# A change to a kernel

A Trainium2 kernel in raw Bass. Each change is traced through the code before it is run; then its result is given, and at the end why.

## The inputs

From the reference program:

~~~python
kernel_name = 'mk_vit_tower_d1_tok_img256_r4_ccaee5'
~~~

The reference program's inputs, by name, type and shape:

~~~text
x: float32 [4, 64, 56, 56]
L0_tok_w1: float32 [192, 64]
L0_tok_b1: float32 [192]
L0_tok_w2: float32 [64, 64]
L0_tok_b2: float32 [64]
L0_tok_pos_emb: float32 [7, 7]
L0_attn_Wq: float32 [64, 64]
L0_attn_Wk: float32 [64, 64]
L0_attn_Wv: float32 [64, 64]
L0_ffn_Wr: float32 [64, 8]
L0_ffn_br: float32 [8]
L0_ffn_W1: float32 [8, 64, 128]
L0_ffn_b1: float32 [8, 128]
L0_ffn_W2: float32 [8, 128, 64]
L0_ffn_b2: float32 [8, 64]
L0_ffn_gamma: float32 [64]
L0_ffn_beta: float32 [64]
~~~

## The kernel

This version passes the check below. Parts that the changes do not touch are left out, as marked.

~~~python
import math
import numpy as np
import concourse.bass as bass
from concourse import mybir
from contextlib import ExitStack
F32 = mybir.dt.float32
F16 = mybir.dt.float16
BF16 = mybir.dt.bfloat16
I32 = mybir.dt.int32
LOW = F16
ALU = mybir.AluOpType
ACT = mybir.ActivationFunctionType
AX = mybir.AxisListType
B, C, HT = 4, 64, 56
WS, NH = 4, 8
WT = WS * WS
NTOK = HT * HT
NW = HT // WS
NPAIR = NW * NW // 2
TILES = -(-NTOK // 128)
UT = 5
UPB = TILES // UT
UNITS = B * UPB
UP = UT * 4
UC = UP * WT
UTOK = UT * 128
HF = UTOK // 2
NE, NF = 8, 128
EPS = 1e-5
RW = HT + 2
RAWW = 6 + HT * RW + 2
KC = 512
NKC = 3
UPRIGHT = 12
REST = NTOK - 128 * UPRIGHT - KC * NKC
CAPACITY = float(math.ceil(B * NTOK * 1.25 / NE))
HEAD_ROWS = 20
C_ID, C_REP, C_HEAD, C_BLOCK, C_EDGE = 0, 128, 256, 264, 272
C_RANK = C_EDGE + TILES * WT
C_DIAG = C_RANK + NE
C_END = C_DIAG + B
# ... lines 42 to 68 left out
W_END = 595
X_W1, X_W2, X_B2, X_B1, X_B2T = 0, NF, NF + C, NF + 2 * C, NF + 2 * C + 1
X_END = NF + 2 * C + 2
def vit_tower(nc, x, wts, Wq, Wk, Wv, Wr, br, experts, gamma, beta, cst, out, tok):
    ctx = ExitStack()
    with ctx:
        def sb(name, shape, dt=F32):
            return ctx.enter_context(nc.sbuf_tensor(name, shape, dt))
        def sem(name):
            return ctx.enter_context(nc.semaphore(name))
        two = ctx.enter_context(nc.psum_tensor("banks34", [128, 1024], F32))
        bank = [two[:, 512 * (i - 3):512 * (i - 3) + 512] if i in (3, 4) else ctx.enter_context(nc.psum_tensor(f"bank{i}", [128, 512], F32)) for i in range(8)]
# ... lines 81 to 83 left out
        xv = sb("xv", [128, B * TILES, C])
        xt = sb("xt", [128, B * TILES * 128], F16)
# ... lines 86 to 100 left out
        def cut(n, dt=F32):
            words = n if dt in (F32, I32) else -(-n // 2)
            a = scr[:, at[0]:at[0] + words]
            at[0] += words
            assert at[0] <= 22300, at[0]
            return a if dt == F32 else a.bitcast(dt)
# ... lines 107 to 123 left out
        GROUP = 5
        NP = 2 * GROUP
        GROUPS = TILES // GROUP
        un = cut(UTOK)
        p32 = [cut(UTOK) for _ in range(NP)]
        qh = [cut(UTOK, F16) for _ in range(3)]
        ql = [cut(UTOK, F16) for _ in range(3)]
# ... lines 131 to 157 left out
        sc = sb("sc", [128, 4])
# ... lines 159 to 162 left out
        S = {n: sem(n) for n in (
# ... lines 164 to 187 left out
            "win_scores_ready",
            "scores_max_ready",
            "scores_shifted",
            "win_exp_ready",
            "probs_transposed",
            "probs_t_copied",
            "win_out_ready",
            "win_out_picked",
            "win_out_transposed",
            "win_out_t_copied",
            "projection_ready",
            "residual_ready",
            "variance_ready",
            "root_ready",
            "tokens_normed",
            "tokens_transposed",
            "tokens_t_copied",
            "window_phase_done",
            "glob_weights_centred",
            "glob_products_ready",
            "product_max_ready",
            "product_part_ready",
            "job_computed",
            "job_used",
            "query_high",
            "maxima_ready",
            "energies_ready",
            "exp_ready",
            "step_added",
            "sums_copied",
            "expert_input_ready",
            "expert_input_transposed",
            "expert_input_t_copied",
            "router_step_vector",
            "router_step_tensor",
            "logits_shifted",
            "router_exp_ready",
# ... lines 225 to 241 left out
            def __init__(self, eng, name):
                self.eng, self.sem, self.n = eng, S[name], 0
            def __call__(self, ins, lag=0, meanwhile=None):
                self.n += 1
                ins.then_inc(self.sem, 1)
                if meanwhile:
                    meanwhile()
                if self.n > lag:
                    self.eng.wait_ge(self.sem, self.n - lag)
            def mark(self, ins):
                self.n += 1
                ins.then_inc(self.sem, 1)
                return self.n
            def done(self, n):
                self.eng.wait_ge(self.sem, n)
        def halves(ap):
            return ap.rearrange("p (n q) -> p n q", q=WT)
        def bc(ap, shape):
            return ap.to_broadcast(shape)
        def tk(ap, c=C):
            return ap.rearrange("p (t c) -> p t c", c=c)
        def unit_tiles(u):
            return slice(u * UT, u * UT + UT)
        PAIRS = UT * NKC
        LEAD = 5
        def global_order():
            queue = [(i, n) for i in range(1, UNITS) for n in range(PAIRS)]
            def pairs(n):
                got = []
                for _ in range(min(n, len(queue))):
                    i, k = queue.pop(0)
                    got.append(("M", i, k))
                    if k == PAIRS - 1:
                        got.append(("L", i, 0))
                return got
            work = [("Q", 0, 0), ("Q", 0, 1)] + [("M", 0, n) for n in range(PAIRS)] + [("L", 0, 0)]
            work += [("Q", 1, 0), ("Q", 1, 1), ("T", 0, 0), ("T", 0, 1)]
            for g in range(UNITS * GROUPS):
                j, r = divmod(g, GROUPS)
                steps = [GROUP * r + k for k in range(GROUP)]
                work += [("E", j, k) for k in steps]
                if r == GROUPS - 1 and j + 1 < UNITS:
                    work += [("T", j + 1, 0), ("T", j + 1, 1)]
                work += [("V", j, steps[0])]
                if r == 0 and j >= 1:
                    work += [("F", j - 1, 0)]
                work += [("V", j, steps[1])]
                work += pairs(3)
                work += [("V", j, k) for k in steps[2:]]
                if g < LEAD:
                    work += pairs(1)
                if r == 2 and j + 2 < UNITS:
                    work += [("Q", j + 2, 0), ("Q", j + 2, 1)]
            return work + [("F", UNITS - 1, 0)]
        global_work = global_order()
        WRITES = {"E": 2, "M": 2, "L": 1, "Q": 1, "T": 1, "F": 1, "V": 0}
        STEP_NS = {"E": 136, "V": 270, "M": 222, "Q": 138, "T": 40, "F": 112, "L": 120}
        LAST_NS = {"E": 136, "V": 270, "M": 4, "Q": 276, "T": 140, "F": 1005, "L": 100}
        DONE_NS = {"E": 300, "V": 432, "M": 386, "Q": 300, "T": 220, "F": 275, "L": 200}
        TURN_NS = 95
        HANDOVER_NS = 56
        def norm_ns(i, n):
            r, k = divmod(n, GROUP)
            if i == 0:
                return 0
            if r == 1:
                return (715, 525, 525, 521, 120)[k]
            return {(2, GROUP - 1): 690, (3, GROUP - 1): 800}.get((r, k), 0)
        def bank_order():
            free = {k: 0 for k in (0, 1, 2, 3, 5, 6, 7)}
            pe, act, dve, last, choice = 0, 0, 0, "E", {}
            exp_end, step_end, sums, shifted = {}, {}, {}, {}
            for kind, i, n in global_work:
                wait = 0
                if kind == "V":
                    wait = max(exp_end[i, n], sums.get(i - 1, 0) if n == 0 else 0)
                elif kind == "E" and n == 0:
                    wait = shifted[i]
                    if i >= 1:
                        act = max(act, step_end[i - 1, TILES - 1] + 100) + 910
                        sums[i - 1] = act + HANDOVER_NS
                elif kind == "F" and i < UNITS - 1:
                    wait = sums[i]
                for part in range(max(WRITES[kind], 1)):
                    if kind == "V":
                        ready = wait
                    elif (kind, n) == ("T", 1):
                        k = choice[kind, i, 0, 0]
                        ready = 0
                    else:
                        k = min(free, key=lambda z: (free[z], z))
                        if (kind, i) == ("F", UNITS - 1):
                            k = 5
                        ready = max(wait, free[k])
                    if kind == "M" and part == 1:
                        pe = max(pe, ready)
                    else:
                        pe = max(pe + (STEP_NS[kind] if kind == last else STEP_NS[kind] + TURN_NS), ready) + LAST_NS[kind]
                    last, done = kind, pe + DONE_NS[kind]
                    if kind == "V":
                        step_end[i, n] = done
                        dve += norm_ns(i, n)
                        continue
                    choice[kind, i, n, part] = k
                    start = max(dve, done + 40)
                    if kind == "E":
                        g = i * TILES + n
                        start = max(act, done + 108, step_end[divmod(g - NP, TILES)] + 80 if g >= NP else 0)
                        act, end = start + 410, start + 530
                        exp_end[i, n] = end + HANDOVER_NS
# ... lines 352 to 367 left out
        job_of, njobs = {}, 0
        for kind, i, n in global_work:
# ... lines 370 to 372 left out
        STAGES = 8
        def unit_of(it, stage):
            u = it - stage
            return u if 0 <= u < UNITS else None
        def bands_needed(u):
            b, s_ = u // UPB, u % UPB
            return NW * b + min(NW, -(-UP * (s_ + 1) // (NW // 2)))
        def band_rows(u):
            s_ = u % UPB
            return list(range(8 * UT * s_ // NW, min(NW, 8 * UT * (s_ + 1) // NW)))
        def band(b, a_):
            return (out[b].rearrange("(a i b j) c -> a b i (j c)", a=NW, i=WS, b=NW)[a_],
                    tok[b].rearrange("(n i j) c -> n i (j c)", i=WS, j=WS)[a_ * NW:(a_ + 1) * NW])
        def out_bank(kind, i, n, part=0):
            return bank[bank_of[kind, i, n, part]]
        @block.sync
        def _(sp):
            def load_x(b):
                head = HEAD_ROWS if b == 0 else 0
                image = []
                for hf in range(2):
                    off = 4 * (1 - hf)
                    image.append(raw[b % 2][64 * hf:64 * hf + 64, off:off + HT * RW].rearrange("p (r c) -> p r c", c=RW))
                    if head:
                        sp.dma_start(image[hf][:, 0:head, 0:HT], x[b, :, 2:2 + head, :]).then_inc(S["image_head_loaded"], 16)
                for hf, im in enumerate(image):
                    sp.dma_start(im[:, head:HT - 2, 0:HT], x[b, :, 2 + head:HT, :]).then_inc(S[f"image_loaded{b % 2}"], 16)
                    sp.dma_start(im[:, HT - 2:HT, 0:HT], x[b, :, 0:2, :]).then_inc(S[f"image_loaded{b % 2}"], 16)
            sp.dma_start(wt[:, :], wts).then_inc(S["win_weights_loaded"], 16)
            load_x(0)
            load_x(1)
            for d, s in ((wq2, Wq), (wk2, Wk), (wv2, Wv)):
                for hf in range(2):
                    sp.dma_start(d[:, 64 * hf:64 * hf + 64], s).then_inc(S["glob_weights_loaded"], 16)
            sp.dma_start(wr[:, :], Wr).then_inc(S["glob_weights_loaded"], 16)
            sp.dma_start(brr[:, :], br.to_broadcast([B, NE])).then_inc(S["glob_weights_loaded"], 16)
            sp.dma_start(gar[:, :], gamma.to_broadcast([128, C])).then_inc(S["glob_weights_loaded"], 16)
            sp.dma_start(ber[:, :], beta.to_broadcast([128, C])).then_inc(S["glob_weights_loaded"], 16)
            for b in range(2, B):
                sp.wait_ge(S["band_ordered"], NW * (b - 1))
                load_x(b)
            sp.wait_ge(S["window_phase_done"], 1)
            sp.wait_ge(S["expert_chosen"], 2)
            for b in range(B):
                for k in range(2):
                    e = sp.value_load(chosen_at[b:b + 1, k:k + 1], min_val=0, max_val=NE - 1)
                    sp.dma_start(chosen[:, 2 * b + k, :], experts[bass.ds(e, 1)].rearrange("e p c -> p (e c)")).then_inc(S[f"expert_loaded{b}"], 16)
            def bands(u):
                sp.wait_ge(S[f"tokens_out{u % 2}"], 16 * (u // 2 + 1))
                for a_ in band_rows(u)[0::2 if u == UNITS - 1 else 1]:
                    dst, src = band(u // UPB, a_)
                    sp.dma_start(dst, src).then_inc(S["out_stored"], 16)
            for u in range(UNITS):
                sp.wait_ge(S["out_ready"], u + 1)
                dst = tok[u // UPB].rearrange("(t p) c -> p t c", p=128)[:, u % UPB * UT:u % UPB * UT + UT, :]
                sp.dma_start(dst, yo[u % 2]).then_inc(S[f"tokens_out{u % 2}"], 16)
                if 1 <= u < UNITS - 1:
                    bands(u - 1)
            bands(UNITS - 1)
            sp.wait_ge(S["out_stored"], 16 * B * NW)
        NW1 = 16
        NW2 = 16 * (6 + 4)
# ... lines 435 to 448 left out
            def wrap(b, r0=0, r1=HT):
                if r1 < HT:
                    g.wait_ge(S["image_head_loaded"], 32)
                else:
                    g.wait_ge(S[f"image_loaded{b % 2}"], 64 * (b // 2 + 1))
                rows = raw[b % 2][64:128, 0:HT * RW].rearrange("p (r c) -> p r c", c=RW)
                ch(g.tensor_copy(rows[:, r0:r1, HT:HT + 2], rows[:, r0:r1, 0:2]))
            def order(b, wi):
                band = raw[b % 2][:, 6 + wi * WS * RW:6 + (wi + 1) * WS * RW].rearrange("p (i c) -> p i c", c=RW)
                src = band[:, :, 0:56].rearrange("p i (m q) -> p m i q", q=8)[:, :, :, 0:4]
                at0 = b * UPB * UC + wi * (NW // 2) * WT
                dst = xw[:, at0:at0 + (NW // 2) * WT].rearrange("p (m i q) -> p m i q", i=WS, q=WS)
                g.tensor_copy(dst, src).then_inc(S["band_ordered"], 1)
                g.wait_ge(S["band_ordered"], NW * b + wi + 1)
            def s_shift(u):
                g.wait_ge(S["scores_max_ready"], 2 * u + 2)
                s = s1.rearrange("p (n k) -> p n k", k=WT)
                g.tensor_tensor(s, s, bc(mx.rearrange("p (n o) -> p n o", o=1), [128, UT * NH, WT]), ALU.subtract).then_inc(S["scores_shifted"], 1)
                g.wait_ge(S["scores_shifted"], u + 1)
# ... lines 468 to 483 left out
            def root(n, stats):
                var, y = (stats[:, k * UT:(k + 1) * UT] for k in (3, 4))
                g.wait_ge(S["variance_ready"], n + 1)
                g.tensor_tensor(y, var, nhalf[:, :], ALU.pow).then_inc(S["root_ready"], 1)
# ... lines 488 to 513 left out
            def add_beta(i):
                g.wait_ge(S["expert_input_ready"], i + 1)
                hu = h[:, unit_tiles(i), :]
                ch(g.tensor_tensor(hu, hu, bc(ber[:, :].rearrange("p (o c) -> p o c", o=1), [128, UT, C]), ALU.add))
# ... lines 518 to 525 left out
            def out_rest(u):
                g.wait_ge(S["out_normed"], u + 1)
                y3 = tk(y2[u % 2])
                ch(g.tensor_tensor(y3, y3, bc(gar[:, :].rearrange("p (o c) -> p o c", o=1), [128, UT, C]), ALU.mult))
                if u >= 2:
                    g.wait_ge(S[f"tokens_out{u % 2}"], 16 * (u // 2))
                g.tensor_tensor(yo[u % 2], y3, h[:, unit_tiles(u), :], ALU.add).then_inc(S["out_ready"], 1)
                g.wait_ge(S["out_ready"], u + 1)
# ... lines 534 to 538 left out
        def _(a):
# ... lines 540 to 544 left out
            def out_t_copy(u):
                a.wait_ge(S["win_out_transposed"], u + 1)
                if u >= 1:
                    a.wait_ge(S["projection_ready"], u)
                a.activation(ots, bank[7][:, 0:384], ACT.Copy).then_inc(S["win_out_t_copied"], 1)
            def place_queries(u):
                a.wait_ge(S["queries_projected"], u + 1)
                if u >= 2:
                    a.wait_ge(S["win_scores_ready"], u - 1)
                for hf in range(2):
                    r = slice(64 * hf, 64 * hf + 64)
                    a.activation(qb[u % 2][r, :, 16 * hf:16 * hf + 16], halves(bank[0][r, 0:UC]), ACT.Identity,
                                 bias=bqs[r, :], scale=float(1 / math.sqrt(C / NH))).then_inc(S["queries_placed"], 1)
            def probs_t_copy(u):
                a.wait_ge(S["probs_transposed"], u + 1)
                if u >= 1:
                    a.wait_ge(S["win_out_ready"], u)
                a.activation(pts.rearrange("p n (w k) -> p n w k", k=WT)[:, :, 0::2, :],
                             two[:, 0:UTOK].rearrange("p (n w k) -> p n w k", w=2, k=WT), ACT.Copy).then_inc(S["probs_t_copied"], 1)
            def bias_keys(u):
                a.wait_ge(S["keys_projected"], u + 1)
                if u >= 1:
                    a.wait_ge(S["key_head_masked"], 8 * u)
                a.activation(kk, bank[1][:, 0:UC], ACT.Identity, bias=bkc).then_inc(S["keys_biased"], 1)
            def win_exp(u):
                a.wait_ge(S["scores_shifted"], u + 1)
                if u >= 1:
                    a.wait_ge(S["probs_transposed"], u)
                a.activation(pn, s1, ACT.Exp).then_inc(S["win_exp_ready"], 1)
            def tokens_t_copy(u):
                a.wait_ge(S["tokens_transposed"], u + 1)
                a.activation(xt[:, u * UTOK:(u + 1) * UTOK], bank[2][:, :].bitcast(F16)[:, 0:UTOK], ACT.Copy).then_inc(S["tokens_t_copied"], 1)
            def place_values(u):
                a.wait_ge(S["values_repeated"], u + 1)
                if u >= 2:
                    a.wait_ge(S["win_out_ready"], u - 1)
                for q in range(4):
                    r = slice(32 * q, 32 * q + 32)
                    a.activation(vb[u % 2][r, :, 16 * q:16 * q + 16].rearrange("p (i n) c -> p i n c", i=2),
                                 two[r, :].rearrange("p (i n) -> p i n", i=2)[:, :, 0:UC].rearrange("p i (n c) -> p i n c", c=16), ACT.Copy).then_inc(S["values_placed"], 1)
            def copy_values(u):
                a.wait_ge(S["values_projected"], u + 1)
                if u >= 1:
                    a.wait_ge(S["values_repeated"], u)
                for odd in range(2):
                    r = slice(64 * odd, 64 * odd + 64)
                    a.activation(v2[r].rearrange("p (n k c) -> p n k c", k=2, c=8)[:, :, odd, :],
                                 bank[2][r, 0:UC].rearrange("p (n c) -> p n c", c=8), ACT.Copy).then_inc(S["values_copied"], 1)
            a.wait_ge(S["buffers_zeroed"], 1)
            a.wait_ge(S["setup_done"], 1)
            a.activation(an[0:C, :], ones[0:C, :], ACT.Copy, scale=bvc).then_inc(S["value_bias_ready"], 1)
            for it in range(UNITS + STAGES):
                for stage, work in ((3, win_exp), (7, tokens_t_copy), (1, bias_keys), (2, place_values), (1, copy_values),
# ... lines 598 to 603 left out
            def q_high(i, hf):
                if i >= 3 and hf == 0:
                    a.wait_ge(S["energies_ready"], 2 * TILES * (i - 2))
                a.wait_ge(S["job_computed"], job_of["Q", i, hf, 0] + 1)
                a.activation(qh[i % 3][:, HF * hf:HF * hf + HF], out_bank("Q", i, hf)[:, 0:HF], ACT.Copy).then_inc(S["query_high"], 1)
            def unnorm(i):
                a.wait_ge(S["step_added"], (i + 1) * TILES)
                if i >= 1:
                    a.wait_ge(S["job_computed"], job_of["F", i - 1, 0, 0] + 1)
                for hf in range(2):
                    r = slice(64 * hf, 64 * hf + 64)
                    a.activation(un[r, HF * hf:HF * hf + HF], bank[4][r, 0:HF], ACT.Copy).then_inc(S["sums_copied"], 1)
            def exponentials(i, k):
                g = i * TILES + k
                if k == 0 and i >= 1:
                    unnorm(i - 1)
                if g >= NP:
                    a.wait_ge(S["step_added"], g - NP + 1)
                for hf in range(2):
                    a.wait_ge(S["energies_ready"], 2 * g + hf + 1)
                    a.activation(p32[g % NP][:, HF * hf:HF * hf + HF], out_bank("E", i, k, hf)[:, 0:HF], ACT.Exp, scale=sc[:, 1:2]).then_inc(S["exp_ready"], 1)
            for kind, i, n in global_work:
                if kind == "Q":
                    q_high(i, n)
                elif kind == "E":
                    exponentials(i, n)
            unnorm(UNITS - 1)
            for j, (src, dst, n) in enumerate(((3, 4, NE), (3, 4, NE), (17, 18, 2))):
                a.wait_ge(S["logits_shifted"], j + 1)
                a.activation(rt[0:B, 8 * dst:8 * dst + n], rt[0:B, 8 * src:8 * src + n], ACT.Exp).then_inc(S["router_exp_ready"], 1)
            a.activation(gelu1, nhalf[:, 0:1], ACT.Gelu).then_inc(S["gelu_loaded"], 1)
            def input_t_copy(u):
                a.wait_ge(S["expert_input_transposed"], u + 1)
                if u >= 2:
                    a.wait_ge(S["hidden_sums_ready"], 4 * (u - 1))
                a.activation(xt3[u % 2], bank[0][:, 0:HF], ACT.Copy).then_inc(S["expert_input_t_copied"], 1)
            def hidden(u):
                if u >= 2:
                    a.wait_ge(S["expert_sums_ready"], u - 1)
                for k in range(2):
                    for side in range(2):
                        n = 2 * k + side
                        a.wait_ge(S["hidden_sums_ready"], 4 * u + n + 1)
                        bk_ = 2 * (u // UPB) + k
                        a.activation(hs[u % 2][k][:, HF * side:HF * side + HF], bank[2 + n][:, 0:HF], ACT.Gelu, bias=chosen[:, bk_, X_B1:X_B1 + 1])\
                            .then_inc(S["hidden_ready"], 1)
            def sums_copy(u):
                a.wait_ge(S["expert_sums_ready"], u + 1)
                a.wait_ge(S["second_weights_ready"], 3 * (u // UPB) + 3)
                if u >= 2:
                    a.wait_ge(S["expert_out_ready"], u - 1)
                a.activation(ys[u % 2], bank[1][:, 0:HF], ACT.Identity, bias=b2t[:, 2 * (u // UPB) + 1:2 * (u // UPB) + 2]).then_inc(S["expert_sums_copied"], 1)
            input_t_copy(0)
            for u in range(UNITS):
# ... lines 658 to 669 left out
        def _(t):
# ... lines 671 to 674 left out
            t.wait_ge(S["value_bias_ready"], 1)
            t.matmul(bank[7][:, 0:C], an[0:C, :], w2b[0:C, 0:C], start=True, stop=True).then_inc(S["value_bias_projected"], 1)
            def keys(u):
                t.wait_ge(S["band_ordered"], bands_needed(u))
                if u >= 1:
                    t.wait_ge(S["keys_biased"], u)
                t.matmul(bank[1][:, 0:UC], wkb, xw[:, u * UC:(u + 1) * UC], start=True, stop=True).then_inc(S["keys_projected"], 1)
            def queries(u):
                if u >= 3:
                    t.wait_ge(S["win_out_picked"], u - 2)
                t.matmul(bank[0][:, 0:UC], wqb, xw[:, u * UC:(u + 1) * UC], start=True, stop=True).then_inc(S["queries_projected"], 1)
            def values_of_unit(u):
                if u >= 1:
                    t.wait_ge(S["values_copied"], 2 * u)
                if u >= 6:
                    t.wait_ge(S["tokens_t_copied"], u - 5)
                for j in range(UT):
                    for odd in range(2):
                        l = t.matmul(bank[2][64 * odd:64 * odd + 64, C * j:C * j + C], xw[:, u * UC + 64 * j:u * UC + 64 * j + 64],
                                     wvb[:, C * odd:C * odd + C], start=True, stop=True)
                l.then_inc(S["values_projected"], 1)
            def repeat_values(u):
                t.wait_ge(S["values_copied"], 2 * u + 2)
                if u >= 2:
                    t.wait_ge(S["probs_t_copied"], u - 1)
                if u >= 1:
                    t.wait_ge(S["values_placed"], 4 * u)
                for j in range(4):
                    for q in range(4):
                        at = C_REP + 32 * j
                        l = t.matmul(bank[3 + j // 2][32 * q:32 * q + 32, j % 2 * 160:j % 2 * 160 + 160].rearrange("p (n c) -> p n c", c=16),
                                     cs[:, at:at + 32], v2.rearrange("p (n c) -> p n c", c=C)[:, :, 16 * q:16 * q + 16], start=True, stop=True)
                l.then_inc(S["values_repeated"], 1)
            def scores(u):
                t.wait_ge(S["queries_placed"], 2 * u + 2)
                t.wait_ge(S["key_head_masked"], 8 * u + 8)
                if u >= 1:
                    t.wait_ge(S["scores_max_ready"], 2 * u - 1)
                for p in range(UP):
                    tt, q = p // 4, p % 4
                    l = t.matmul(bank[5 + tt // 4][32 * q:32 * q + 32, tt % 4 * 128:tt % 4 * 128 + 128],
                                 qb[u % 2][:, p, :], km[:, p, :, :], start=True, stop=True)
                l.then_inc(S["win_scores_ready"], 1)
            def probs_turn(u):
                t.wait_ge(S["win_exp_ready"], u + 1)
                if u >= 1:
                    t.wait_ge(S["probs_t_copied"], u)
                t.wait_ge(S["values_placed"], 4 * min(u + 2, UNITS))
                for i in range(UT):
                    l = t.transpose(bank[3 + i // 4][:, i % 4 * 128:i % 4 * 128 + 128], pn[:, i * 128:i * 128 + 128], ident)
                l.then_inc(S["probs_transposed"], 1)
# ... lines 726 to 738 left out
            def out_turn(u):
                t.wait_ge(S["win_out_picked"], u + 1)
                t.wait_ge(S["residual_ready"], u + 1)
                for j in range(3):
                    l = t.transpose(bank[7][:, 128 * j:128 * j + 128], o[:, 128 * j:128 * j + 128], ident)
                l.then_inc(S["win_out_transposed"], 1)
            def project(u):
                t.wait_ge(S["win_out_t_copied"], u + 1)
                for j in range(3):
                    l = t.matmul(bank[7][:, 128 * j:128 * j + 128], ots[:, 128 * j:128 * j + 128], w2b, start=True, stop=True)
                l.then_inc(S["projection_ready"], 1)
            def tokens_turn(u):
                t.wait_ge(S["tokens_normed"], u + 1)
                t.wait_ge(S["values_copied"], 2 * min(u + 6, UNITS))
                if u >= 1:
# ... lines 754 to 762 left out
            for it in range(UNITS + STAGES):
# ... lines 764 to 768 left out
                if it == UNITS + 1:
                    t.wait_ge(S["glob_weights_centred"], 3)
                    t.matmul(bank[5][:, 0:128], wq2[:, :], wk2[:, :], start=True, stop=True).then_inc(S["glob_products_ready"], 1)
                    t.transpose(bank[5][:, 128:192], wv2[:, :], cs[0:64, C_ID:C_ID + 64]).then_inc(S["glob_products_ready"], 1)
                elif it == UNITS + 2:
                    t.wait_ge(S["product_max_ready"], 1)
                    t.matmul(bank[6][0:1, 0:128], sc[:, 0:1], ident, start=True, stop=True).then_inc(S["glob_products_ready"], 1)
                elif it == UNITS + 3:
                    t.wait_ge(S["product_max_ready"], 2)
                    t.matmul(bank[6][:, 128:129], ones[0:1, :], sc[0:1, 3:4], start=True, stop=True).then_inc(S["glob_products_ready"], 1)
            t.wait_ge(S["product_part_ready"], 3)
            t.wait_ge(S["window_phase_done"], 1)
            t.wait_ge(S["tokens_t_copied"], UNITS)
            last_exp, last_use = {}, {}
            def freed(kind, i, n, part=0):
                k = bank_of[kind, i, n, part]
                if (kind, n) == ("T", 1):
                    last_use[k] = job_of[kind, i, n, part] + 1
                    return bank[k]
                if last_exp.get(k):
                    t.wait_ge(S["exp_ready"], last_exp[k])
                if last_use.get(k):
                    t.wait_ge(S["job_used"], last_use[k])
                last_exp[k], last_use[k] = (2 * (i * TILES + n) + part + 1, 0) if kind == "E" else (0, job_of[kind, i, n, part] + 1)
                return bank[k]
            def q_proj(i, hf):
                bk_ = freed("Q", i, hf)
                c0 = i * UTOK + hf * HF
                for j in range(3):
                    l = t.matmul(bk_[:, 0:HF], a3[:, j, :], xt[:, c0:c0 + HF], start=j == 0, stop=j == 2)
                l.then_inc(S["job_computed"], 1)
            def q_max(i, n):
                tt, kc = n // NKC, n % NKC
                if n == 0:
                    t.wait_ge(S["query_high"], 2 * i + 2)
                pair = [freed("M", i, n, side) for side in range(2)]
                for side in range(2):
                    r = slice(64 * side, 64 * side + 64)
                    c0 = (i // UPB * TILES + UPRIGHT * side) * 128 + kc * KC
                    t.matmul(pair[side][:, 0:KC], qh[i % 3][r, tt * 128:tt * 128 + 128], xt[r, c0:c0 + KC], start=True, stop=True).then_inc(S["job_computed"], 1)
            def q_max_rest(i):
                bk_ = freed("L", i, 0)
                c0 = (i // UPB * TILES + UPRIGHT) * 128 + NKC * KC
                for tt in range(UT):
                    l = t.matmul(bk_[:, REST * tt:REST * tt + REST], qh[i % 3][64:128, tt * 128:tt * 128 + 128], xt[64:128, c0:c0 + REST], start=True, stop=True)
                l.then_inc(S["job_computed"], 1)
            def max_rows(i, hf):
                t.wait_ge(S["maxima_ready"], i + 1)
                bk_ = freed("T", i, hf)
                r = slice(32 + 64 * hf, 64 + 64 * hf)
                for c0 in (0, 128, 256):
                    lo = hf * HF + c0
                    n = min(128, HF - c0)
                    while n > 0:
                        tt, p0 = lo // 128, lo % 128
                        m = min(n, 128 - p0)
                        l = t.matmul(bk_[r, lo - hf * HF:lo - hf * HF + m], zm[:, tt, 32:64], id16[:, p0:p0 + m], start=True, stop=True)
                        lo += m
                        n -= m
                l.then_inc(S["job_computed"], 1)
            def finish(i):
                t.wait_ge(S["sums_copied"], 2 * i + 2)
                bk_ = freed("F", i, 0)
                for j in range(UT):
                    l = t.matmul(bk_[:, 66 * j:66 * j + 66], un[:, 128 * j:128 * j + 128], wvx[:, :], start=True, stop=True)
                l.then_inc(S["job_computed"], 1)
            def energies(i, k):
                if k == 0:
                    t.wait_ge(S["job_used"], job_of["T", i, 1, 0] + 1)
                kt = i // UPB * TILES + k
                for hf in range(2):
                    bk_ = freed("E", i, k, hf)
                    for j, q in enumerate((qh, ql)):
                        l = t.matmul(bk_[:, 0:HF], xt[:, kt * 128:kt * 128 + 128], q[i % 3][:, HF * hf:HF * hf + HF], start=j == 0, stop=j == 1)
                    l.then_inc(S["energies_ready"], 1)
            def values(i, k):
                s = i * TILES + k
                kt = i // UPB * TILES + k
                if k == 0 and i >= 1:
                    t.wait_ge(S["sums_copied"], 2 * i)
                t.wait_ge(S["exp_ready"], 2 * s + 2)
                for hf in range(2):
                    l = t.matmul(bank[4][64 * hf:64 * hf + 64, 0:HF], xv[:, kt, :], p32[s % NP][:, HF * hf:HF * hf + HF], start=k == 0, stop=k == TILES - 1)
                l.then_inc(S["step_added"], 1)
            for kind, i, n in global_work:
                if kind == "E":
                    energies(i, n)
                elif kind == "V":
                    values(i, n)
                elif kind == "M":
                    q_max(i, n)
                elif kind == "L":
                    q_max_rest(i)
                elif kind == "Q":
                    q_proj(i, n)
                elif kind == "T":
                    max_rows(i, n)
                else:
                    finish(i)
            def keep_warm(bk_, n):
                for _ in range(n):
                    t.matmul(bk_[:, 0:HF], xt[:, 0:128], xt[:, 0:HF], start=True, stop=True)
            t.wait_ge(S["exp_ready"], 2 * UNITS * TILES)
            t.wait_ge(S["expert_input_ready"], UNITS - 1)
            for b in range(B - 1):
                t.matmul(bank[4][0:64, 384 + b:385 + b], acc3[:, b, :], ones[:, 0:1], start=True, stop=True)
            for i in range(TILES):
                if i == TILES - UT:
# ... lines 877 to 880 left out
            t.wait_ge(S["router_step_vector"], 1)
            t.matmul(bank[6][0:B, 16:16 + NE], acc3t[0:64, :], wr[:, :], start=True, stop=True).then_inc(S["router_step_tensor"], 1)
            keep_warm(bank[2], 8)
            t.wait_ge(S["router_step_vector"], 2)
            t.matmul(bank[6][0:B, 32:32 + NE], ones[0:B, 0:B], rt[0:B, 0:NE], start=True, stop=True).then_inc(S["router_step_tensor"], 1)
            keep_warm(bank[2], 36)
            t.wait_ge(S["router_step_vector"], 3)
            t.matmul(bank[6][:, 64:64 + 2 * B], ones[0:B, :], gates[0:B, :], start=True, stop=True).then_inc(S["router_step_tensor"], 1)
            def turn(u):
                if u >= 1:
                    t.wait_ge(S["expert_input_t_copied"], u)
                for j in range(2):
                    pair = x3[:, u * UT + 2 * j:u * UT + 2 * j + 2, :].rearrange("p t c -> p (t c)")
                    t.transpose(bank[0][:, 128 * j:128 * j + 128], pair, ident)
                for side in range(2):
                    r = slice(64 * side, 64 * side + 64)
                    l = t.matmul(bank[0][r, 256:HF], x3[r, u * UT + 4, :], cs[r, C_ID + 64 * side:C_ID + 64 * side + 64], start=True, stop=True)
                l.then_inc(S["expert_input_transposed"], 1)
            def first(u):
                t.wait_ge(S["expert_input_t_copied"], u + 1)
                if u % UPB == 0:
                    t.wait_ge(S[f"expert_loaded{u // UPB}"], 32)
                for k in range(2):
                    for side in range(2):
                        n = 2 * k + side
                        if u >= 1:
                            t.wait_ge(S["hidden_ready"], 4 * (u - 1) + n + 1)
                        r = slice(64 * side, 64 * side + 64)
                        t.matmul(bank[2 + n][:, 0:HF], chosen[r, 2 * (u // UPB) + k, X_W1:X_W1 + NF], xt3[u % 2][r, :], start=True, stop=True).then_inc(S["hidden_sums_ready"], 1)
            def second(u):
                if u % UPB == 0:
                    t.wait_ge(S["second_weights_ready"], 3 * (u // UPB) + 3)
                if u >= 1:
                    t.wait_ge(S["expert_sums_copied"], u)
                t.wait_ge(S["hidden_ready"], 4 * u + 4)
                for k in range(2):
                    for side in range(2):
                        l = t.matmul(bank[1][64 * side:64 * side + 64, 0:HF], w2s[:, 2 * (u // UPB) + k, :], hs[u % 2][k][:, HF * side:HF * side + HF],
                                     start=k == 0, stop=k == 1)
                l.then_inc(S["expert_sums_ready"], 1)
            def turn_back(u):
                t.wait_ge(S["expert_sums_copied"], u + 1)
                if u >= 2:
                    t.wait_ge(S["expert_out_read"], u - 1)
                for j in range(2):
                    t.transpose(bank[6 + u % 2][:, 128 * j:128 * j + 128], ys[u % 2][:, 128 * j:128 * j + 128], ident)
                for side in range(2):
                    r = slice(64 * side, 64 * side + 64)
                    l = t.matmul(bank[6 + u % 2][r, 256:HF], ys[u % 2][r, 256:HF], cs[r, C_ID + 64 * side:C_ID + 64 * side + 64], start=True, stop=True)
                l.then_inc(S["expert_out_ready"], 1)
# ... lines 931 to 943 left out
        def _(v_):
            v = v_
            ch = Chain(v, "vector_chain")
            NORM = 6
# ... lines 948 to 971 left out
            def split(src, dst, n):
                ch(v.tensor_copy(dst[:, :, 0:n], src[:, :, 0:n]))
                return v.tensor_tensor(dst[:, :, C:C + n], src[:, :, 0:n], dst[:, :, 0:n], ALU.subtract)
            def centre_weights():
                v.wait_ge(S["glob_weights_loaded"], NW2)
                for wgt in (wq2, wk2, wv2):
                    for hf in (1, 0):
                        l = v.tensor_scalar(wgt[:, 64 * hf:64 * hf + 64], wgt[:, 64 * hf:64 * hf + 64], wgt[:, 63:64], None, ALU.subtract)
                        if hf:
                            ch(l)
                    l.then_inc(S["glob_weights_centred"], 1)
            def product_max():
                v.wait_ge(S["glob_products_ready"], 2)
                ch(v.tensor_copy(wvx[:, 0:64], bank[5][:, 128:192]))
                ch(v.tensor_tensor(wvx[:, 64:66], cs[:, C_ID + 63:C_ID + 65], cs[:, C_ID + 127:C_ID + 129], ALU.add))
                ch(v.tensor_copy(an[:, :], bank[5][:, 0:128]))
                v.tensor_reduce(sc[:, 0:1], an[:, :], AX.X, ALU.max, apply_absolute_value=True).then_inc(S["product_max_ready"], 1)
                v.wait_ge(S["band_ordered"], 3 * NW)
                ch(v.memset(un, 0.0))
            def product_top():
                v.wait_ge(S["glob_products_ready"], 3)
                ch(v.tensor_reduce(sc[0:1, 3:4], bank[6][0:1, 0:128], AX.X, ALU.max))
                v.tensor_scalar(sc[0:1, 3:4], sc[0:1, 3:4], 1e-30, None, ALU.max).then_inc(S["product_max_ready"], 1)
            def product_parts():
                v.wait_ge(S["glob_products_ready"], 4)
                ch(v.tensor_copy(sc[:, 1:2], bank[6][:, 128:129]))
                ch(v.reciprocal(sc[:, 2:3], sc[:, 1:2]))
                ch(v.tensor_scalar(an[:, :], an[:, :], sc[:, 2:3], None, ALU.mult))
                for j in range(3):
                    v.tensor_copy(a3[:, j, :], an[:, :]).then_inc(S["product_part_ready"], 1)
                    if j < 2:
                        v.wait_ge(S["product_part_ready"], j + 1)
                        ch(v.tensor_tensor(an[:, :], an[:, :], a3[:, j, :], ALU.subtract))
# ... lines 1005 to 1021 left out
            def biased_scores(u):
# ... lines 1023 to 1037 left out
                return part
            def score_max(u, part):
                v.wait_ge(S["vector_chain"], part)
                v.wait_ge(S["scores_max_ready"], 2 * u + 1)
                v.tensor_reduce(mx, s1.rearrange("p (n k) -> p n k", k=WT), AX.X, ALU.max).then_inc(S["scores_max_ready"], 1)
            def residual(u):
                v.wait_ge(S["projection_ready"], u + 1)
                hu = h[:, unit_tiles(u), :]
                v.tensor_tensor(hu, bank[7][:, 0:UT * C].rearrange("p (t c) -> p t c", c=C),
                                bc(b2r.rearrange("p (o c) -> p o c", o=1), [128, UT, C]), ALU.add).then_inc(S["residual_ready"], 1)
            def out_scale(u):
                v.wait_ge(S["win_out_ready"], u + 1)
                sums = bank[0][:, 0:UT * (C + NH)].rearrange("p (t c) -> p t c", c=C + NH)
                return ch.mark(v.reciprocal(tk(rden, NH), sums[:, :, C:C + NH]))
            def normed_out(u, scaled):
                sums = bank[0][:, 0:UT * (C + NH)].rearrange("p (t c) -> p t c", c=C + NH)
                if u >= 1:
                    v.wait_ge(S["win_out_transposed"], u)
                ch.done(scaled)
                v.tensor_tensor(o[:, 0:UT * C].rearrange("p (t h d) -> p t h d", h=NH, d=8), sums[:, :, 0:C].rearrange("p t (h d) -> p t h d", d=8),
                                bc(rden.rearrange("p (t h o) -> p t h o", h=NH, o=1), [128, UT, NH, 8]), ALU.mult).then_inc(S["win_out_picked"], 1)
            def low_tokens(u):
                v.wait_ge(S["tokens_high"], u + 1)
                xvu = xv[:, unit_tiles(u), 0:63]
                v.tensor_tensor(xnu[:, :, C:C + 63], xvu, xnu[:, :, 0:63], ALU.subtract).then_inc(S["tokens_normed"], 1)
            def head_key(u, hh):
                v.tensor_scalar(km[:, :, hh, :], halves(kk), cs[:, C_HEAD + hh:C_HEAD + hh + 1], None, ALU.mult).then_inc(S["key_head_masked"], 1)
# ... lines 1065 to 1068 left out
                def masks(h0):
                    if uk is not None:
                        if h0 == 0:
                            v.wait_ge(S["keys_biased"], uk + 1)
                            if uk >= 1:
                                v.wait_ge(S["win_scores_ready"], uk)
                        for hh in range(h0, h0 + 2):
                            head_key(uk, hh)
# ... lines 1077 to 1125 left out
            def q_low(i, hf):
                v.wait_ge(S["query_high"], 2 * i + hf + 1)
                c = slice(HF * hf, HF * hf + HF)
                v.tensor_tensor(ql[i % 3][:, c], out_bank("Q", i, hf)[:, 0:HF], qh[i % 3][:, c], ALU.subtract).then_inc(S["job_used"], 1)
            def k_max(i, n, side):
                v.wait_ge(S["job_computed"], job_of["M", i, n, side] + 1)
                if n == 0 and side == 0 and i >= 2:
                    v.wait_ge(S["maxima_ready"], i - 1)
                k = 2 * (n % NKC) + side
                v.tensor_reduce(mxk[i % 2][:, n // NKC, k:k + 1], out_bank("M", i, n, side)[:, 0:KC], AX.X, ALU.max).then_inc(S["job_used"], 1)
            def k_max_rest(i):
                v.wait_ge(S["job_computed"], job_of["L", i, 0, 0] + 1)
                v.tensor_reduce(mxk[i % 2][:, :, 2 * NKC:2 * NKC + 1], out_bank("L", i, 0)[:, 0:UT * REST].rearrange("p (t k) -> p t k", k=REST), AX.X, ALU.max)\
                    .then_inc(S["job_used"], 1)
            def q_shift(i, n):
                v.wait_ge(S["job_computed"], job_of["T", i, n, 0] + 1)
                c = slice(HF * n, HF * n + HF)
                v.tensor_tensor(qh[i % 3][32:64, c], out_bank("T", i, n)[32 + 64 * n:64 + 64 * n, 0:HF], qh[i % 3][32:64, c], ALU.add).then_inc(S["job_used"], 1)
            def top(i):
                v.wait_ge(S["job_used"], job_of["L", i, 0, 0] + 1)
                if i >= 1:
                    v.wait_ge(S["job_computed"], job_of["T", i - 1, 1, 0] + 1)
                ch(v.tensor_reduce(mq, mxk[i % 2], AX.X, ALU.max))
                v.tensor_scalar(zm[:, :, 63:64], mq.rearrange("p (t o) -> p t o", o=1), -1.0, None, ALU.mult).then_inc(S["maxima_ready"], 1)
            def close(i):
                v.wait_ge(S["job_computed"], job_of["F", i, 0, 0] + 1)
                pr = out_bank("F", i, 0)[:, 0:66 * UT].rearrange("p (t c) -> p t c", c=66)
                a3_ = tk(att)
                ch(v.reciprocal(rd.rearrange("p (t o) -> p t o", o=1), pr[:, :, 64:65]))
                ch(v.tensor_scalar(rd, rd, float(C) ** -0.5, None, ALU.mult))
                l = v.tensor_tensor(a3_, pr[:, :, 0:C], bc(rd.rearrange("p (t o) -> p t o", o=1), [128, UT, C]), ALU.mult)
                l.then_inc(S["job_used"], 1)
                v.wait_ge(S["job_used"], job_of["F", i, 0, 0] + 1)
                hu = h[:, unit_tiles(i), :]
                ch(v.tensor_tensor(hu, hu, a3_, ALU.add))
            def close_norm(i, j):
                norm_stage(UNITS + i, j, h[:, unit_tiles(i), :], x3[:, unit_tiles(i), :], i % UPB == UPB - 1, S["expert_input_ready"])
            def image_sums(i):
                b = i // UPB
                v.wait_ge(S["expert_input_ready"], i + 1)
                dst = ln_q[:, 0:C] if i % UPB else acc3[:, b, :]
                ch(v.tensor_reduce(dst, x3[:, unit_tiles(i), :].rearrange("p t c -> p c t"), AX.X, ALU.add))
                if i % UPB:
                    ch(v.tensor_tensor(acc3[:, b, :], acc3[:, b, :], dst, ALU.add))
# ... lines 1170 to 1195 left out
            R = lambda j, n=NE: rt[0:B, 8 * j:8 * j + n]
            ch(v.tensor_tensor(R(1), bank[6][0:B, 16:16 + NE], brr[:, :], ALU.add))
            def softmax(src, dst, k):
                ch(v.tensor_reduce(R(2, 1), src, AX.X, ALU.max))
                v.tensor_scalar(R(3), src, R(2, 1), None, ALU.subtract).then_inc(S["logits_shifted"], 1)
                v.wait_ge(S["router_exp_ready"], k)
                ch(v.tensor_reduce(R(5, 1), R(4), AX.X, ALU.add))
                ch(v.reciprocal(R(6, 1), R(5, 1)))
                return v.tensor_scalar(dst, R(4), R(6, 1), None, ALU.mult)
# ... lines 1205 to 1230 left out
            def weigh(b):
                v.wait_ge(S[f"expert_loaded{b}"], 32)
                w = chosen[:, 2 * b:2 * b + 2, X_W2:X_W2 + 2 * C].rearrange("p n (w c) -> p n w c", c=C)
                ch(v.tensor_reduce(expert_mean.rearrange("p (n w) -> p n w", w=2), w, AX.X, ALU.add))
                ch(v.tensor_scalar(expert_mean, expert_mean, 1.0 / C, None, ALU.mult))
                for k in range(2):
                    n = 2 * b + k
                    gt = gate[:, n:n + 1]
                    v.tensor_scalar(w2s[:, n, :], chosen[:, n, X_W2:X_W2 + C], expert_mean[:, 2 * k:2 * k + 1], gt, ALU.subtract, ALU.mult).then_inc(S["second_weights_ready"], 1)
                    ch(v.tensor_scalar(b2t[:, n:n + 1], chosen[:, n, X_B2T:X_B2T + 1], expert_mean[:, 2 * k + 1:2 * k + 2], gt, ALU.subtract, ALU.mult))
                v.tensor_tensor(b2t[:, 2 * b + 1:2 * b + 2], b2t[:, 2 * b:2 * b + 1], b2t[:, 2 * b + 1:2 * b + 2], ALU.add).then_inc(S["second_weights_ready"], 1)
            weigh(0)
            def norm_tail(u):
                y = ln_s3[u % 2][:, 4 * UT:5 * UT]
                v.wait_ge(S["root_ready"], 2 * UNITS + u + 1)
                if u >= 2:
                    v.wait_ge(S["out_ready"], u - 1)
                v.tensor_tensor(tk(y2[u % 2]), tk(ln_c3[u % 2]), bc(y.rearrange("p (t o) -> p t o", o=1), [128, UT, C]), ALU.mult)\
                    .then_inc(S["out_normed"], 1)
# ... lines 1250 to 1273 left out
_W = ["x", "wts", "Wq", "Wk", "Wv", "Wr", "br", "experts", "gamma", "beta", "cst"]
def kernel(**i):
# ... lines 1276 to 1282 left out
    for hf in range(2):
# ... lines 1284 to 1295 left out
    for hf in range(2):
# ... lines 1297 to 1300 left out
    experts[:, :, X_B2T] = np.tile(a["L0_ffn_b2"], (1, 2))
# ... lines 1302 to 1307 left out
    for name in _W:
        arrays[f"in_{name}"] = np.ascontiguousarray(given[name])
        args.append(nc.dram_tensor(f"in_{name}", arrays[f"in_{name}"].shape, mybir.dt.from_np(arrays[f"in_{name}"].dtype), kind="ExternalInput").ap())
    args.append(nc.dram_tensor("out", (B, NTOK, C), F32, kind="ExternalOutput").ap())
    args.append(nc.dram_tensor("tokens", (B, TILES * 128, C), F32, kind="Internal").ap())
# ... lines 1313 to 1316 left out
~~~

## The check

Each version is built for the chip and then run in the instruction-level simulator with its race detector on. The run must end, and the outputs must be finite and agree with the reference within bounds. A version can fail by a data race, a semaphore race, a deadlock, NaN or inf, wrong values, a read of memory that it has not written, or a refusal by the build. The simulator fills memory that was never written with NaN and refuses most reads of bytes that still belong to an earlier tile. The race detector takes semaphore waits and drains, with what follows from them, as order. Queue order serves between TensorE's matmuls and transposes, except in the row-tile case below; on another engine it does not order a compute instruction's write after an earlier compute instruction's read, whatever the distance. It also counts as data races, when nothing orders them, two engines on one PSUM bank and 32-partition quadrant, reads included; two matmuls from different row tiles of one tiling mode into one bank and quadrant; and two Pool instructions in which different Q7 cores both read or both write the same 16 partitions, the cores being counted from each operand's start partition. A wait on an engine's compute instruction covers its earlier compute instructions. Most reads of SBUF or PSUM bytes last written under another tensor's name are refused, padding included.

## Change 1, to the kernel above

~~~diff
--- before.py
+++ after.py
@@ -203,6 +203,7 @@
             "tokens_transposed",
             "tokens_t_copied",
             "window_phase_done",
+            "last_values_doubled",
             "glob_weights_centred",
             "glob_products_ready",
             "product_max_ready",
@@ -294,6 +295,8 @@
                     work += [("Q", j + 2, 0), ("Q", j + 2, 1)]
             return work + [("F", UNITS - 1, 0)]
         global_work = global_order()
+        def writes(kind, n):
+            return 1 if (kind, n) == ("E", TILES - 1) else WRITES[kind]
         WRITES = {"E": 2, "M": 2, "L": 1, "Q": 1, "T": 1, "F": 1, "V": 0}
         STEP_NS = {"E": 136, "V": 270, "M": 222, "Q": 138, "T": 40, "F": 112, "L": 120}
         LAST_NS = {"E": 136, "V": 270, "M": 4, "Q": 276, "T": 140, "F": 1005, "L": 100}
@@ -322,7 +325,7 @@
                         sums[i - 1] = act + HANDOVER_NS
                 elif kind == "F" and i < UNITS - 1:
                     wait = sums[i]
-                for part in range(max(WRITES[kind], 1)):
+                for part in range(max(writes(kind, n), 1)):
                     if kind == "V":
                         ready = wait
                     elif (kind, n) == ("T", 1):
@@ -411,6 +414,12 @@
             for b in range(2, B):
                 sp.wait_ge(S["band_ordered"], NW * (b - 1))
                 load_x(b)
+            for b in range(B):
+                sp.wait_ge(S["tokens_normed"], (b + 1) * UPB)
+                if b >= 1:
+                    sp.wait_ge(S["last_values_doubled"], 16 * b)
+                last = (b + 1) * TILES - 1
+                sp.dma_start(xv[64:128, last, :], xv[0:64, last, :]).then_inc(S["last_values_doubled"], 16)
             sp.wait_ge(S["window_phase_done"], 1)
             sp.wait_ge(S["expert_chosen"], 2)
             for b in range(B):
@@ -619,6 +628,10 @@
                     unnorm(i - 1)
                 if g >= NP:
                     a.wait_ge(S["step_added"], g - NP + 1)
+                if k == TILES - 1:
+                    a.wait_ge(S["energies_ready"], 2 * g + 2)
+                    a.activation(p32[g % NP][:, 0:HF], out_bank("E", i, k)[:, 0:HF], ACT.Exp, scale=sc[:, 1:2]).then_inc(S["exp_ready"], 2)
+                    return
                 for hf in range(2):
                     a.wait_ge(S["energies_ready"], 2 * g + hf + 1)
                     a.activation(p32[g % NP][:, HF * hf:HF * hf + HF], out_bank("E", i, k, hf)[:, 0:HF], ACT.Exp, scale=sc[:, 1:2]).then_inc(S["exp_ready"], 1)
@@ -789,7 +802,7 @@
                     t.wait_ge(S["exp_ready"], last_exp[k])
                 if last_use.get(k):
                     t.wait_ge(S["job_used"], last_use[k])
-                last_exp[k], last_use[k] = (2 * (i * TILES + n) + part + 1, 0) if kind == "E" else (0, job_of[kind, i, n, part] + 1)
+                last_exp[k], last_use[k] = (2 * (i * TILES + n) + 3 - writes("E", n) + part, 0) if kind == "E" else (0, job_of[kind, i, n, part] + 1)
                 return bank[k]
             def q_proj(i, hf):
                 bk_ = freed("Q", i, hf)
@@ -836,6 +849,13 @@
                 if k == 0:
                     t.wait_ge(S["job_used"], job_of["T", i, 1, 0] + 1)
                 kt = i // UPB * TILES + k
+                if k == TILES - 1:
+                    bk_ = freed("E", i, k, 0)
+                    for j, q in enumerate((qh, ql)):
+                        for hf in range(2):
+                            l = t.matmul(bk_[64 * hf:64 * hf + 64, 0:HF], xt[:, kt * 128:kt * 128 + 64], q[i % 3][:, HF * hf:HF * hf + HF], start=j == 0, stop=j == 1)
+                    l.then_inc(S["energies_ready"], 2)
+                    return
                 for hf in range(2):
                     bk_ = freed("E", i, k, hf)
                     for j, q in enumerate((qh, ql)):
@@ -847,6 +867,13 @@
                 if k == 0 and i >= 1:
                     t.wait_ge(S["sums_copied"], 2 * i)
                 t.wait_ge(S["exp_ready"], 2 * s + 2)
+                if k == TILES - 1:
+                    t.wait_ge(S["last_values_doubled"], 16 * (i // UPB + 1))
+                    for hf in range(2):
+                        r = slice(64 * hf, 64 * hf + 64)
+                        l = t.matmul(bank[4][r, 0:HF], xv[r, kt, :], p32[s % NP][r, 0:HF], start=False, stop=True)
+                    l.then_inc(S["step_added"], 1)
+                    return
                 for hf in range(2):
                     l = t.matmul(bank[4][64 * hf:64 * hf + 64, 0:HF], xv[:, kt, :], p32[s % NP][:, HF * hf:HF * hf + HF], start=k == 0, stop=k == TILES - 1)
                 l.then_inc(S["step_added"], 1)
~~~

### Trace

1. The diff in order.
 - A new semaphore name, `last_values_doubled`.
 - A helper `writes(kind, n)`, which gives 1 for `("E", TILES - 1)`.
 - `bank_order` loops over `writes` parts, so the last energy step of a unit gets one bank.
 - Sync: four DMAs copy `xv[0:64, last, :]` into `xv[64:128, last, :]`.
 - `exponentials`: at `k == TILES - 1`, one activation over `[128, HF]` with an increment of 2.
 - `freed`: the exp count becomes `3 - writes("E", n) + part`.
 - `energies`: at the last k, four matmuls into two partition halves of one bank, with an increment of 2.
 - `values`: at the last k, two 64-row matmuls into bank 4, behind a wait on the DMA.

2. Sizes. NTOK = 56*56 = 3136 and TILES = 25, so tile 24 holds 3136 - 3072 = 64 tokens, on partitions 0-63. UT = 5, UPB = 5, UNITS = 20, UTOK = 640, HF = 320. The new code drops the 64 padded keys and uses partitions 64-127 for the second query half.

3. Name binding. `writes` is defined before `WRITES` but reads it only when called from `bank_order`, after both exist. In `freed` it is evaluated only when `kind == "E"`, where `n` is k. Closed.

4. Does anything still ask for `("E", i, 24, 1)`? `exponentials` returns before its `hf` loop, using `out_bank("E", i, k)` with part 0. `energies` returns after `freed("E", i, k, 0)`. The unprinted part of `bank_order` and of the `job_of` loop is not guessed at. The printed users agree.

5. Counts. An ordinary E step takes `exp_ready` from 2g to 2g+1 and 2g+2; the last takes it from 2g to 2g+2 at once. `freed` gives 2g + 3 - 2 + part = 2g+1+part ordinarily and 2g + 3 - 1 = 2g+2 at the last step. Trips: g=0 part 0 gives 1; g=24 gives 50; g=499 gives 1000. The tail wait is `2 * UNITS * TILES` = 1000, and 20*(48+2) = 1000. `energies_ready` has the same sums, and the `q_high` wait `2 * TILES * (i - 2)` lands on 50-multiples. No waiter needs an intermediate value of the last step. Is an increment of 2 accepted? The Trainium skill lists DMA semaphores at 16 and compute semaphores at 1, without describing a refusal of 2; the printed calls pass an amount freely to `then_inc`. This remains a small build risk.

6. Energies at k=24. Stationary is `xt[:, kt*128:kt*128+64]`, 128 rows by 64 columns fp16; moving is `q[...]` with 320 columns; outputs are partitions 0-63 and 64-127 of one bank, 1280 bytes, within 2 KiB. Starts at 0 and 64 are legal column tiles. Order is j=0 hf0, j=0 hf1, j=1 hf0, j=1 hf1. Does the hf1 `start` wipe hf0's open sum? The Trainium skill's PSUM page says the zero region is the bank times the quadrants written, and that groups in different quadrants are independent. hf0 owns quadrants 0-1 and hf1 quadrants 2-3. It does not. All four use all 128 rows, so no row-tile conflict arises. The increment sits on the fourth; the TensorE page says matmuls complete in program order, so 2g+2 covers all four.

7. Activation at k=24. It waits for `energies_ready` 2g+2 and, for g >= 10, `step_added` g-9, which frees the `p32` slot. It reads all 128 partitions of columns 0-319, all written by step 6, and writes `p32[g % NP][:, 0:HF]`. Columns 320-639 keep old data, but the new `values` branch reads only `0:HF`. `sc[:, 1:2]` comes from a broadcast of one maximum, so the same scale serves both halves. The next owner of the bank waits through `last_exp` = 2g+2, so no engine shares the bank.

8. Values at k=24. hf0 contracts `xv[0:64]` with `p32[0:64]` (first query half) into bank 4 rows 0-63; hf1 contracts `xv[64:128]` with `p32[64:128]` (second half) into rows 64-127. Both operands share a start partition in each. `start=False` is right, since k=0 started each half and k=24 is never the first. Do row tiles 0 and 64 collide? They share the bank but write quadrants 0-1 and 2-3; the check names bank and quadrant together. The k=23 pair used full 128 rows, a different tiling mode, for which queue order serves; the kernel's `turn` also goes from full transposes to half-row matmuls in bank 0. The next unit's k=0 waits `sums_copied`, so it starts after `unnorm` read the bank. `step_added` on hf1 covers hf0.

9. Who wrote `xv[64:128, kt, :]` and when? The DMA for image b waits `tokens_normed` (b+1)*5: 5, 10, 15, 20. The increment sits on `low_tokens`, which reads `xv` of that unit after `tokens_high`. So that vector read, and what it waited on, are ended before the DMA overwrites the padded rows. `scale_tokens` is left out; the printed chain places its `xv` writing before `low_tokens`. Column 63 is copied along with the rest, so whatever it holds for a real key is doubled, as the sum needs. The source rows of the DMA have no printed later writer.

10. Is any later reader relying on zeros in the padded rows? Printed readers of `xv` are `low_tokens` and `values`. Energies read `xt`, which `tokens_t_copy` makes from the transposed normed tokens; residual and norms use `h` and `x3`. `x3` of unit i is written before other units of its image finish reading `xv`, so `x3` cannot be `xv`. The copies reach only the new branch.

11. Semaphore of the DMAs. Each DMA after the first waits 16*b before issue, so increments never overlap: 16, 32, 48, 64. `values` waits 16*(i//5+1), 16 for i=0..4 and 64 for i=15..19. The DMA page asks for the full multiple of 16; it has it, and no race is left on that semaphore.

12. Could sync block? It waits `tokens_normed` only after loading images 2 and 3, so the window phase has all its inputs. That phase does not depend on the expert loads that follow. The first `values` at k=24 comes in the global phase, after `window_phase_done`. No cycle. The DMA is SBUF to SBUF, 64 partitions of 256 contiguous bytes, partitions through dim 0.

13. Could new bank choices deadlock? `freed` only waits on earlier jobs in `global_work`, and activation takes E steps in that same order. The two T steps remain adjacent, so bank sharing between them is unharmed.

14. Weighing. No fault was found. The riskiest new access is the 64-row read `xv[r, kt, :]` with r = 64:128, closed by `t.wait_ge(S["last_values_doubled"], 16 * (i // UPB + 1))` together with the `tokens_normed` wait. What is left is the increment of 2 and the unprinted lines. The forecast is a pass.

Verdict before the run: it passes the check (chance of passing: 82 in 100).

### Result

The version passed the check. It also gave the right result on a Trainium2 chip.

## Why change 1 passed

A near version failed with a semaphore race:

~~~text
SemaphoreRace: PE (I-7508) waits for semaphore $145 last_values_doubled >= 16, which can be met by SP (I-84) (incremented it to 16) and also by SP (I-90) (incremented it to 64): on hardware the wait may pass after either.
~~~

From that version to this one:

~~~diff
--- before.py
+++ after.py
@@ -417,4 +417,6 @@
             for b in range(B):
                 sp.wait_ge(S["tokens_normed"], (b + 1) * UPB)
+                if b >= 1:
+                    sp.wait_ge(S["last_values_doubled"], 16 * b)
                 last = (b + 1) * TILES - 1
                 sp.dma_start(xv[64:128, last, :], xv[0:64, last, :]).then_inc(S["last_values_doubled"], 16)
~~~

The place that could most easily break is the count of `last_values_doubled`. Four DMAs share it, each with `.then_inc(S["last_values_doubled"], 16)`, and PE waits for `16 * (i // UPB + 1)`. The near version lacked `if b >= 1:` / `sp.wait_ge(S["last_values_doubled"], 16 * b)`. Its message says the PE wait for 16 can be met by SP (I-84), which brought it to 16, and also by SP (I-90), which brought it to 64. Those values fit the first and fourth DMAs.

The `tokens_normed` waits say when the source is ready, not that the earlier copy has landed. The deciding rule comes from the Trainium skill's DMA page and agrees with the message: up to 16 engines add to the semaphore independently, so with two DMAs in flight the later one's increments can fill the earlier one's count.

In this version the second, third and fourth DMAs are issued after 16, 32 and 48. The count therefore passes 16 only after the first copy is whole, and likewise 32 and 48; 64 needs all four. The rest also holds: the two `start` matmuls write different quadrants, and the `exp_ready` and `energies_ready` totals stay 1000. This version passed and was right on the chip. The near version's chip behaviour is not run.

The trace in hindsight. Step 11 decided it: the waits of 16, 32 and 48 keep the increments apart, which is what the near version's message turns on. Step 3 is false where it says `writes` reads `WRITES` "only when called from `bank_order`"; `freed` also calls `writes("E", n)`, which reads it for every n but 24. Nothing follows from it, since `WRITES` exists by then. Steps 4, 9 and 10 rest partly on left-out lines: the job tables, the writers of `xv`, and the definition of `x3`. Step 9 also claims more than the print shows: it says that "the printed chain" places the `xv` writing before `low_tokens`, but the print has only the wait on `tokens_high`, with no line of `scale_tokens`. The result settles step 5's doubt, since the build took the compute increment of 2 and the chip result was right.

To carry over. When a change adds several DMAs that increment one semaphore while another engine waits for an intermediate multiple of 16, check that each DMA which that wait does not count is issued only after the wait, or after the full count of the DMAs that the wait counts.
